# Scratch-column filler instructions added to the Pool normalisation and the Vector statistics of a gated cross-attention + FFN kernel

A Trainium2 kernel in raw Bass, reviewed for correctness before it was run.

## The reference

~~~python
import numpy as np
import jax
import jax.numpy as jnp
def _softmax(x, axis=-1):
    return jax.nn.softmax(x, axis=axis)
def _gelu(x):
    return jax.nn.gelu(x, approximate=True)
def _silu(x):
    return jax.nn.silu(x)
def _sigmoid(x):
    return jax.nn.sigmoid(x)
def _layernorm(x, axis=-1, eps=1e-05):
    m = jnp.mean(x, axis=axis, keepdims=True)
    v = jnp.var(x, axis=axis, keepdims=True)
    return (x - m) / jnp.sqrt(v + eps)
def _scatter_add(tgt, idx, src, axis=0):
    return tgt.at[idx].add(src)
def _segment_sum(src, seg, n):
    return jax.ops.segment_sum(src, seg, n)
kernel_name = 'mk_flamingo_gated_d1_seqx_r2_d109e3'
def setup_inputs(seed: int=0):
    np.random.seed(seed)
    _w = jnp.asarray
    def _rec_inputs():
        import jax
        import jax.numpy as jnp
        _rk = jax.random.key(seed)
        x = -0.000125 + 0.9999 * jax.random.normal(jax.random.fold_in(_rk, 1), (8, 512, 2048), jnp.float32)
        _lenS = 512 - jax.random.randint(jax.random.fold_in(_rk, 7), (8,), 0, max(1, 512 // 4) + 1, jnp.int32)
        _lenS2 = 512 - jax.random.randint(jax.random.fold_in(_rk, 8), (8,), 0, max(1, 512 // 4) + 1, jnp.int32)
        _ctx_4096P = jax.random.normal(jax.random.fold_in(_rk, 11), (8, 16, 2048), jnp.float32)
        _ctx_4096c = jax.random.dirichlet(jax.random.fold_in(_rk, 511), 0.3 * jnp.ones((16,), jnp.float32), (8, 512))
        _ctx_4096t = jnp.einsum('bsk,bkd->bsd', _ctx_4096c, _ctx_4096P)
        _ctx_4096t = _ctx_4096t * jax.lax.rsqrt(jnp.mean(jnp.square(_ctx_4096t)) + 1e-12) * 0.953939
        ctx_4096 = -1.52775e-05 + 0.999936 * (_ctx_4096t + 0.3 * jax.random.normal(jax.random.fold_in(_rk, 611), (8, 512, 2048), jnp.float32))
        _validS = jnp.arange(512)[None, :] < _lenS[:, None]
        _validS2 = jnp.arange(512)[None, :] < _lenS2[:, None]
        _causal = jnp.tril(jnp.ones((512, 512), dtype=bool))
        mask_Bx1x4096_ff1 = jnp.where(jnp.ones((8, 1, 2048), dtype=bool), 1.0, 0.0).astype(jnp.float32)
        _g = jax.random.normal(jax.random.fold_in(_rk, 9001), (2, 1), jnp.float32)
        _g = jnp.sign(_g) * jnp.maximum(jnp.abs(_g), 1.0) + (_g == 0) * 1.0
        g_xattn = _g[0]
        g_ffn = _g[1]
        return (x, ctx_4096, mask_Bx1x4096_ff1, g_xattn, g_ffn)
    x, ctx_4096, mask_Bx1x4096_ff1, g_xattn, g_ffn = _rec_inputs()
    def _L0_xattn_setup():
        import jax, jax.numpy as jnp
        import numpy as np
        W = 128
        H = 8
        D = 512
        DK = D // 2
        def _to_patches(x):
            b, d, s = x.shape
            np_ = s // W
            return x.reshape(b, d, np_, W).transpose(0, 2, 1, 3).reshape(b * np_, d, W)
        key = jax.random.key(seed)
        ks = jax.random.split(key, 10)
        B, S = (8, 2048)
        qk = jax.random.normal(ks[0], (B, D, S), dtype=jnp.float32)
        v = jax.random.normal(ks[1], (B, D, S), dtype=jnp.float32)
        masks = jnp.ones((B, 1, S), dtype=jnp.float32)
        sc = 1.0 / np.sqrt(D)
        Wq = jax.random.normal(ks[2], (DK, D), dtype=jnp.float32) * sc
        bq = jnp.zeros((DK,), dtype=jnp.float32)
        Wk = jax.random.normal(ks[3], (DK, D), dtype=jnp.float32) * sc
        bk = jnp.zeros((DK,), dtype=jnp.float32)
        Wv = jax.random.normal(ks[4], (DK, D), dtype=jnp.float32) * sc
        bv = jnp.zeros((DK,), dtype=jnp.float32)
        Wo = jax.random.normal(ks[5], (D, DK), dtype=jnp.float32) * (1.0 / np.sqrt(DK))
        bo = jnp.zeros((D,), dtype=jnp.float32)
        return dict(qk=qk, v=v, masks=masks, Wq=Wq, bq=bq, Wk=Wk, bk=bk, Wv=Wv, bv=bv, Wo=Wo, bo=bo)
    _L0_xattn_all = _L0_xattn_setup()
    _L0_xattn_in = {k: v for k, v in _L0_xattn_all.items() if k in ('Wq', 'bq', 'Wk', 'bk', 'Wv', 'bv', 'Wo', 'bo')}
    del _L0_xattn_all
    def _L0_ffn_setup():
        import jax, jax.numpy as jnp
        import numpy as np
        N_STREAMS = 4
        DIM = 512
        SINKHORN_ITERS = 50
        SINKHORN_TAU = 0.1
        RMS_EPS = 1.1920929e-07
        def sinkhorn_log(logits, num_iters=SINKHORN_ITERS, tau=SINKHORN_TAU):
            Z = logits / tau
            u0 = jnp.zeros(Z.shape[:-1], Z.dtype)
            v0 = jnp.zeros_like(u0)
            def step(carry, _):
                u, v = carry
                u = -jax.nn.logsumexp(Z + v[..., None, :], axis=-1)
                v = -jax.nn.logsumexp(Z + u[..., :, None], axis=-2)
                return ((u, v), None)
            (u, v), _ = jax.lax.scan(step, (u0, v0), None, length=num_iters)
            return jnp.exp(Z + u[..., :, None] + v[..., None, :])
        key = jax.random.key(seed)
        ks = jax.random.split(key, 6)
        B, T = (4, 1024)
        n, C = (N_STREAMS, DIM)
        wd = n * C
        x = jax.random.normal(ks[0], (B, T, wd), dtype=jnp.float32)
        W_res = 0.01 * jax.random.normal(ks[1], (n * n, wd), dtype=jnp.float32)
        W_pre = 0.01 * jax.random.normal(ks[2], (n, wd), dtype=jnp.float32)
        W_post = 0.01 * jax.random.normal(ks[3], (n, wd), dtype=jnp.float32)
        H_res_base = jnp.full((n, n), -0.5, dtype=jnp.float32)
        H_res_base = H_res_base.at[jnp.arange(n), jnp.arange(n)].set(0.0)
        H_pre_base = jnp.zeros((n,), dtype=jnp.float32).at[0].set(1.0)
        H_post_base = jnp.zeros((n,), dtype=jnp.float32)
        gate = jnp.array([5.0], dtype=jnp.float32)
        W_branch = 1.0 / np.sqrt(C) * jax.random.normal(ks[4], (C, C), dtype=jnp.float32)
        return {'x': x, 'W_res': W_res, 'W_pre': W_pre, 'W_post': W_post, 'H_res_base': H_res_base, 'H_pre_base': H_pre_base, 'H_post_base': H_post_base, 'gate': gate, 'W_branch': W_branch}
    _L0_ffn_all = _L0_ffn_setup()
    _L0_ffn_in = {k: v for k, v in _L0_ffn_all.items() if k in ('W_res', 'W_pre', 'W_post', 'H_res_base', 'H_pre_base', 'H_post_base', 'gate', 'W_branch')}
    del _L0_ffn_all
    return {'x': x, 'ctx_4096': ctx_4096, 'mask_Bx1x4096_ff1': mask_Bx1x4096_ff1, 'g_xattn': g_xattn, 'g_ffn': g_ffn, 'L0_xattn_Wq': _L0_xattn_in['Wq'], 'L0_xattn_bq': _L0_xattn_in['bq'], 'L0_xattn_Wk': _L0_xattn_in['Wk'], 'L0_xattn_bk': _L0_xattn_in['bk'], 'L0_xattn_Wv': _L0_xattn_in['Wv'], 'L0_xattn_bv': _L0_xattn_in['bv'], 'L0_xattn_Wo': _L0_xattn_in['Wo'], 'L0_xattn_bo': _L0_xattn_in['bo'], 'L0_ffn_W_res': _L0_ffn_in['W_res'], 'L0_ffn_W_pre': _L0_ffn_in['W_pre'], 'L0_ffn_W_post': _L0_ffn_in['W_post'], 'L0_ffn_H_res_base': _L0_ffn_in['H_res_base'], 'L0_ffn_H_pre_base': _L0_ffn_in['H_pre_base'], 'L0_ffn_H_post_base': _L0_ffn_in['H_post_base'], 'L0_ffn_gate': _L0_ffn_in['gate'], 'L0_ffn_W_branch': _L0_ffn_in['W_branch']}
def reference(x, ctx_4096, mask_Bx1x4096_ff1, g_xattn, g_ffn, L0_xattn_Wq, L0_xattn_bq, L0_xattn_Wk, L0_xattn_bk, L0_xattn_Wv, L0_xattn_bv, L0_xattn_Wo, L0_xattn_bo, L0_ffn_W_res, L0_ffn_W_pre, L0_ffn_W_post, L0_ffn_H_res_base, L0_ffn_H_pre_base, L0_ffn_H_post_base, L0_ffn_gate, L0_ffn_W_branch):
    import jax
    import jax.numpy as jnp
    def _L0_xattn_ref(qk, v, masks, Wq, bq, Wk, bk, Wv, bv, Wo, bo):
        import jax, jax.numpy as jnp
        import numpy as np
        W = 128
        H = 8
        D = 512
        DK = D // 2
        def _to_patches(x):
            b, d, s = x.shape
            np_ = s // W
            return x.reshape(b, d, np_, W).transpose(0, 2, 1, 3).reshape(b * np_, d, W)
        B, _, S = qk.shape
        np_ = S // W
        qp = _to_patches(qk)
        vp = _to_patches(v)
        mp = _to_patches(masks)
        q = jnp.einsum('ed,bdw->bew', Wq, qp) + bq[:, None]
        k = jnp.einsum('ed,bdw->bew', Wk, qp) + bk[:, None]
        val = jnp.einsum('ed,bdw->bew', Wv, vp) + bv[:, None]
        BN = q.shape[0]
        dh = DK // H
        qh = q.reshape(BN, H, dh, W)
        kh = k.reshape(BN, H, dh, W)
        vh = val.reshape(BN, H, dh, W)
        scores = jnp.einsum('bhdi,bhdj->bhij', qh, kh) / jnp.sqrt(jnp.asarray(dh, qh.dtype))
        scores = jnp.where(mp[:, :, None, :] > 0, scores, jnp.asarray(-1000000000.0, scores.dtype))
        attn = jax.nn.softmax(scores, axis=-1)
        o = jnp.einsum('bhij,bhdj->bhdi', attn, vh).reshape(BN, DK, W)
        o = jax.nn.gelu(o, approximate=False)
        out = jnp.einsum('de,bew->bdw', Wo, o) + bo[:, None]
        out = out.reshape(B, np_, D, W).transpose(0, 2, 1, 3).reshape(B, D, S)
        out = out * masks
        return out
    def _L0_ffn_ref(x, W_res, W_pre, W_post, H_res_base, H_pre_base, H_post_base, gate, W_branch):
        import jax, jax.numpy as jnp
        import numpy as np
        N_STREAMS = 4
        DIM = 512
        SINKHORN_ITERS = 50
        SINKHORN_TAU = 0.1
        RMS_EPS = 1.1920929e-07
        def sinkhorn_log(logits, num_iters=SINKHORN_ITERS, tau=SINKHORN_TAU):
            Z = logits / tau
            u0 = jnp.zeros(Z.shape[:-1], Z.dtype)
            v0 = jnp.zeros_like(u0)
            def step(carry, _):
                u, v = carry
                u = -jax.nn.logsumexp(Z + v[..., None, :], axis=-1)
                v = -jax.nn.logsumexp(Z + u[..., :, None], axis=-2)
                return ((u, v), None)
            (u, v), _ = jax.lax.scan(step, (u0, v0), None, length=num_iters)
            return jnp.exp(Z + u[..., :, None] + v[..., None, :])
        B, T, nC = x.shape
        n = N_STREAMS
        C = nC // n
        x_norm = x * jax.lax.rsqrt(jnp.mean(x * x, axis=-1, keepdims=True) + RMS_EPS)
        H_res_logits = (x_norm @ W_res.T).reshape(B, T, n, n) + H_res_base
        H_pre_logits = x_norm @ W_pre.T + H_pre_base
        H_post_logits = x_norm @ W_post.T + H_post_base
        H_res = sinkhorn_log(H_res_logits)
        H_pre = jax.nn.softmax(H_pre_logits, axis=-1)
        H_post = jax.nn.softmax(H_post_logits, axis=-1)
        g = jax.nn.sigmoid(gate)[0]
        I = jnp.eye(n, dtype=H_res.dtype)
        H_res = (1.0 - g) * I + g * H_res
        x_streams = x.reshape(B, T, n, C)
        x_pre = jnp.einsum('btnc,btn->btc', x_streams, H_pre)
        y = x_pre @ W_branch
        x_mixed = jnp.einsum('btij,btjc->btic', H_res, x_streams)
        y_distributed = jnp.einsum('btc,btn->btnc', y, H_post)
        return (x_mixed + y_distributed).reshape(B, T, nC)
    x = x + jnp.tanh(g_xattn[0]) * _L0_xattn_ref(_layernorm(x, axis=-1), ctx_4096, mask_Bx1x4096_ff1, L0_xattn_Wq, L0_xattn_bq, L0_xattn_Wk, L0_xattn_bk, L0_xattn_Wv, L0_xattn_bv, L0_xattn_Wo, L0_xattn_bo)
    x = x + jnp.tanh(g_ffn[0]) * _L0_ffn_ref(_layernorm(x, axis=-1), L0_ffn_W_res, L0_ffn_W_pre, L0_ffn_W_post, L0_ffn_H_res_base, L0_ffn_H_pre_base, L0_ffn_H_post_base, L0_ffn_gate, L0_ffn_W_branch)
    return x
_drawn_inputs = setup_inputs
def setup_inputs(seed=0):
    import zlib
    import numpy as np
    out = dict(_drawn_inputs(seed))
    spreads = {'L0_xattn_bq': (0.0, 0.8),
     'L0_xattn_bk': (0.0, 0.8),
     'L0_xattn_bv': (0.0, 0.1),
     'L0_xattn_bo': (0.0, 0.1),
     'L0_ffn_H_post_base': (0.0, 0.642)}
    factors = {}
    for name, (base, spread) in spreads.items():
        noise = np.random.default_rng([zlib.crc32(name.encode()), seed]).standard_normal(out[name].shape)
        drawn = base * np.exp(spread * noise) if base else spread * noise
        out[name] = jnp.asarray(drawn.astype(out[name].dtype))
    for name, factor in factors.items():
        out[name] = (out[name] * factor).astype(out[name].dtype)
    return out
~~~

## The kernel before

This version passed the check below.

Parts that the change does not touch are left out, as marked.

~~~python
from contextlib import ExitStack
import concourse.bass as bass
from concourse import mybir
F32 = mybir.dt.float32
BF16 = mybir.dt.bfloat16
ALU = mybir.AluOpType
ACT = mybir.ActivationFunctionType
AX = mybir.AxisListType
P = 128
B, D, S = 8, 512, 2048
W = 128
HEADS, DH = 8, 32
E = HEADS * DH
DT = D // P
ET = E // P
HPT = P // DH
CH = 2 * W
NC = S // CH
WPC = CH // W
UNITS = S // W * ET
UPC = UNITS // NC
WO_COLS = 512
NW = S // WO_COLS
SCALE = float(DH) ** -0.5
NEG = -float(2 ** 30)
LN_EPS = 1e-5
RMS_EPS = 1.1920929e-07
N = 4
C = S // N
NL = 32
ITERS = 50
TAU = 0.1
SEG = 10
BD = 16 * 2 * HPT
PROJ = 3 * NC
USES = PROJ + DT * NW
SC = S // P
RETURNS = range(SEG, ITERS, SEG)
SMALL = 10 + 3 * len(RETURNS)
DVE_ATT = 6
DVE_FFN = 343
# ... lines 42 to 57 left out
def program(nc, x, ctx4, mask_bc, mask_t, gates, wq_t, bq, wk_t, bk, wv_t, bv, wo_t, bo, wf_t, base,
            w_branch, ident, stack_i, eye4, out):
    with ExitStack() as ctx:
        def sb(name, shape, dt=F32):
            return ctx.enter_context(nc.sbuf_tensor(name, shape, dt))
        def ps(name):
            return ctx.enter_context(nc.psum_tensor(name, [P, 512], F32))
        def sem(name):
            return ctx.enter_context(nc.semaphore(name))
        xa = sb("xa", [P, DT, S])
        xb = sb("xb", [P, DT, S])
        ctx_sb = sb("ctx_sb", [P, 2, DT, CH])
        xn = sb("xn", [P, 2, DT, CH])
        q_sb = sb("q_sb", [P, 2, ET, CH])
        k_sb = sb("k_sb", [P, 2, ET, CH])
        q_bd = sb("q_bd", [P, 2, ET, WPC, HPT, W])
        k_bd = sb("k_bd", [P, 2, ET, WPC, HPT, W])
        v_t = sb("v_t", [P, 2, WPC, E])
        probs = sb("probs", [P, 2, HPT * W])
        o_sb = sb("o_sb", [P, ET, S])
        maskbc = sb("maskbc", [P, S])
        neg_row = sb("neg_row", [1, S], BF16)
        maskt = sb("maskt", [P, S // W])
        key_bias = sb("key_bias", [P, S // W])
        wq = sb("wq", [P, DT, E])
        wk = sb("wk", [P, DT, E])
        wv = sb("wv", [P, DT, E])
        wo = sb("wo", [P, ET, D])
        wb = sb("wb", [P, C // P, C])
        wf = sb("wf", [P, SC, NL])
        bq_sb = sb("bq_sb", [P, ET])
        bk_sb = sb("bk_sb", [P, ET])
        bv_sb = sb("bv_sb", [P, E])
        bo_sb = sb("bo_sb", [P, DT])
        base_sb = sb("base_sb", [P, NL])
        id_sb = sb("id_sb", [P, P])
        sti = sb("sti", [P, NL])
        eye_sb = sb("eye_sb", [P, N * N])
        eye_g = sb("eye_g", [P, N * N])
        gate_sb = sb("gate_sb", [P, 3])
        gt = sb("gt", [P, 8])
        ones = sb("ones", [P, P])
        ones_bf = sb("ones_bf", [1, P], BF16)
        eps_sb = sb("eps_sb", [P, 1])
        csum = sb("csum", [P, NL])
        bn_a = sb("bn_a", [P, DT, 4, 6])
        mv_a = sb("mv_a", [P, DT, 2])
        ra = sb("ra", [P, 5, DT])
        negm = sb("negm", [P, 2, HPT])
        lnden = sb("lnden", [P, 2, P])
        rden = sb("rden", [P, 2, P])
        bn_b = sb("bn_b", [P, DT, 4, 6])
        mv_b = sb("mv_b", [P, DT, 2])
        rb = sb("rb", [P, 8, DT])
        xt_sb = sb("xt_sb", [P, 2, DT * P])
        wo_tmp = xt_sb
        logit = sb("logit", [P, DT, NL])
        soft = sb("soft", [P, DT, 2, N])
        smx = sb("smx", [P, DT * N])
        sln = sb("sln", [P, DT * N])
        zl = sb("zl", [P, DT, N, N])
        ke = sb("ke", [P, DT, N, N])
        kp = sb("kp", [P, DT, N, N])
        sa = sb("sa", [P, DT, N])
        sv = sb("sv", [P, DT, N])
        ssum = sb("ssum", [P, DT * N])
        cmat = sb("cmat", [P, DT, N, N])
        ccon = sb("ccon", [P, DT, N])
        pre = sb("pre", [P, DT, N])
        post = sb("post", [P, DT, N])
        xpre = sb("xpre", [P, C])
        xpt = sb("xpt", [P, C])
        lgs = xpt
        otile = sb("otile", [P, N, C])
        pr = [ps("pr0"), ps("pr1")]
        s_ps = ps("s_ps")
        st_ps = [ps("st0"), ps("st1")]
        av_ps = ps("av_ps")
# ... lines 136 to 142 left out
        maskt_loaded = sem("maskt_loaded")
        zeroed = sem("zeroed")
        consts_ready = sem("consts_ready")
        csum_full = sem("csum_full")
        gates_act = sem("gates_act")
        setup_done = sem("setup_done")
        var_ready = sem("var_ready")
        rs_act = sem("rs_act")
# ... lines 151 to 189 left out
        WEIGHTS = [
# ... lines 191 to 196 left out
        T_STEP = 2
        LG_STEP = SC // T_STEP
        SOFT_STEP = LG_STEP + 2
        SINK_STEP = SOFT_STEP + 1
        SINK_PER_STEP = 5
        OUT_STEP = 24
        STEPS = UNITS + 2
        block = ctx.enter_context(nc.Block())
        @block.sync
        def _(sp):
# ... lines 207 to 215 left out
                sp.dma_start(maskt[:], mask_t[bass.ds(b, 1)].rearrange("o p w -> (o p) w")).then_inc(maskt_loaded, 16)
            def body(b, more):
                for c in range(NC):
                    sp.wait_ge(qk_ready, b * (2 * NC) + 2 * c + 2)
                    for src, dst in ((q_sb, q_bd), (k_sb, k_bd)):
                        for h in range(HPT):
                            rows = slice(h * DH, (h + 1) * DH)
                            sp.dma_start(dst[rows, c % 2].rearrange("p t w h i -> p (t w) h i")[:, :, h, :],
                                         src[rows, c % 2].rearrange("p t (w i) -> p (t w) i", w=WPC)
                                         ).then_inc(bd_loaded[c % 2], 16)
                    if c + 2 < NC:
                        sp.wait_ge(proj_full, b * USES + 3 * c + 3)
                        load_ctx(b, c + 2)
                if more:
                    sp.wait_ge(proj_full, b * USES + PROJ)
                    load_ctx(b + 1, 0)
                    load_ctx(b + 1, 1)
                    for t in range(DT):
                        sp.wait_ge(x1_added, b * (DT * NW) + NW * (t + 1))
                        load_x(b + 1, t)
                    sp.wait_ge(wo_read, (b + 1) * (DT * NW))
                    load_masks(b + 1)
            for t in range(DT):
                load_x(0, t)
            load_ctx(0, 0)
            load_ctx(0, 1)
            load_masks(0)
            with sp.Fori(0, B - 1) as b:
                body(b, True)
            body(B - 1, False)
        @block.gpsimd
        def _(pool):
            pool.memset(q_bd[:], 0.0).then_inc(zeroed, 1)
            pool.memset(k_bd[:], 0.0).then_inc(zeroed, 1)
            def normalize(b, c):
                if c == 0:
                    pool.wait_ge(xstat_ready, b + 1)
                if c >= 2:
                    pool.wait_ge(proj_full, b * USES + 3 * (c - 2) + 2)
                for t in range(DT):
                    ins = nc.gpsimd.tensor_scalar(xn[:, c % 2, t, :], xa[:, t, c * CH:(c + 1) * CH],
                                                  ra[:, 2, t:t + 1], ra[:, 4, t:t + 1], ALU.mult, ALU.add)
                ins.then_inc(xn_ready, 1)
            def add_attention(b, t, w):
                n = t * NW + w
                pool.wait_ge(wo_read, b * (DT * NW) + n + 1)
                nc.gpsimd.tensor_tensor(xb[:, t, w * WO_COLS:(w + 1) * WO_COLS],
                                        xa[:, t, w * WO_COLS:(w + 1) * WO_COLS],
                                        wo_tmp[:, n % 2, :], ALU.add).then_inc(x1_added, 1)
            def store(bf, t):
                pool.wait_ge(out_ready, bf * DT + t + 1)
                pool.dma_start(outr[bass.ds(bf, 1), t].rearrange("o p s -> (o p) s"),
                               otile[:].rearrange("p n c -> p (n c)")).then_inc(out_stored, 16)
            def body(b, att, ffn):
                if att:
                    for c in range(NC):
                        normalize(b, c)
                if ffn:
                    for t in range(DT):
                        store(b - 1, t)
                if att:
                    for t in range(DT):
                        for w in range(NW):
                            add_attention(b, t, w)
            body(0, True, False)
            with pool.Fori(1, B) as b:
                body(b, True, True)
            body(B, False, True)
            pool.wait_ge(out_stored, 16 * DT * B)
        @block.tensor
        def _(pe):
            def pr_free(b, n):
                if n < 2:
                    pe.wait_ge(wo_read, b * (DT * NW))
                elif n < 3 * NC + 2:
                    c, kind = divmod(n - 2, 3)
                    if kind < 2:
                        pe.wait_ge(qk_ready, b * (2 * NC) + 2 * c + kind + 1)
                    else:
                        pe.wait_ge(v_ready, b * NC + c + 1)
                else:
                    pe.wait_ge(wo_read, b * (DT * NW) + n - 2 - 3 * NC + 1)
            def project(b, c, kind, first):
                n = 3 * c + kind
# ... lines 300 to 302 left out
                if kind < 2:
                    pe.wait_ge(xn_ready, b * NC + c + 1)
                    w = (wq, wk)[kind]
                    for et in range(ET):
# ... lines 307 to 309 left out
                else:
                    pe.wait_ge(ctx_loaded[c % 2], b * (8 * NC) + 16 * (c // 2 + 1))
                    for w in range(WPC):
                        for t in range(DT):
# ... lines 314 to 320 left out
            def scores(b, u, first):
                c, w, et = place(u)
                if u % UPC == 0:
                    pe.wait_ge(bd_loaded[c % 2], b * (BD * NC // 2) + BD * (c // 2 + 1))
                if u == 0:
                    pe.wait_ge(mask_ready, b + 1)
                if not (first and u == 0):
                    pe.wait_ge(max_done, b * UNITS + u)
                win = slice(w * W, (w + 1) * W)
                nc.tensor.matmul(s_ps[:], q_sb[:, c % 2, et, win],
# ... lines 331 to 335 left out
            def scores_t(b, u, first):
                c, w, et = place(u)
                if not (first and u < 2):
                    pe.wait_ge(exp_done, b * UNITS + u - 1)
                win = slice(w * W, (w + 1) * W)
                bank = st_ps[u % 2]
                nc.tensor.matmul(bank[:], k_sb[:, c % 2, et, win],
                                 q_bd[:, c % 2, et, w].rearrange("p h i -> p (h i)"), start=True, stop=False)
                pe.wait_ge(max_done, b * UNITS + u + 1)
                for h in range(HPT):
                    ins = nc.tensor.matmul(bank[:, h * W:(h + 1) * W],
# ... lines 347 to 349 left out
            def values(b, u, first):
                c, w, et = place(u)
                pe.wait_ge(exp_done, b * UNITS + u + 1)
                if u % UPC == 0:
                    pe.wait_ge(v_ready, b * NC + c + 1)
                if not (first and u == 0):
                    pe.wait_ge(o_done, b * UNITS + u)
                for h in range(HPT):
                    rows = slice(h * DH, (h + 1) * DH)
# ... lines 359 to 365 left out
            def output(b, t, w):
                n = PROJ + t * NW + w
                pr_free(b, n)
                if t == 0:
                    pe.wait_ge(gelu_done, b * (ET * NW) + ET * (w + 1))
                for et in range(ET):
                    ins = nc.tensor.matmul(pr[n % 2][:], wo[:, et, t * P:(t + 1) * P],
# ... lines 373 to 375 left out
            def transpose_x(bf, k):
                if k == 0:
                    pe.wait_ge(x1_added, (bf + 1) * (DT * NW))
                else:
                    pe.wait_ge(t_copied, bf * SC + k)
                for t in range(DT):
                    ins = nc.tensor.transpose(f0[:, t * P:(t + 1) * P], xb[:, t, k * P:(k + 1) * P], id_sb[:])
                ins.then_inc(t_full, 1)
            def logits(bf, k):
                pe.wait_ge(t_copied, bf * SC + k + 1)
                g = k % 4
                nc.tensor.matmul(f1[g * NL:(g + 1) * NL, :], wf[:, k, :], xt_sb[:, k % 2, :],
                                 start=(k < 4), stop=(k >= SC - 4)).then_inc(lg_full, 1)
            def select(bf):
                pe.wait_ge(lg_copied, bf + 1)
                pe.wait_ge(t_copied, (bf + 1) * SC)
                for t in range(DT):
                    ins = nc.tensor.matmul(f0[:, t * NL:(t + 1) * NL], lgs[:, t * P:(t + 1) * P], sti[:],
                                           start=True, stop=True)
                ins.then_inc(sel_full, 1)
            def transpose_pre(bf, t):
                pe.wait_ge(xpre_ready, bf * DT + t + 1)
                if t:
                    pe.wait_ge(xt_copied, bf * DT + t)
                for j in range(C // P):
                    ins = nc.tensor.transpose(f0[:, j * P:(j + 1) * P], xpre[:, j * P:(j + 1) * P], id_sb[:])
                ins.then_inc(xt_full, 1)
            def branch(bf, t):
                pe.wait_ge(xt_copied, bf * DT + t + 1)
                if t:
                    pe.wait_ge(out_ready, bf * DT + t)
                for j in range(C // P):
                    ins = nc.tensor.matmul(f1[:], xpt[:, j * P:(j + 1) * P], wb[:, j, :],
                                           start=(j == 0), stop=(j == C // P - 1))
                ins.then_inc(y_full, 1)
            def body(b, att, ffn, first=False):
# ... lines 412 to 417 left out
                        if k < UNITS:
                            scores(b, k, first)
                        if 1 <= k <= UNITS:
                            scores_t(b, k - 1, first)
                        if k >= 2:
                            values(b, k - 2, first)
                        c, r = divmod(k, UPC)
                        if c + 1 < NC and r < 3:
                            project(b, c + 1, r, first)
                    if ffn:
                        for j in range(T_STEP * k, min(T_STEP * k + T_STEP, SC)):
                            transpose_x(bf, j)
                            if j:
                                logits(bf, j - 1)
                        if k == LG_STEP:
                            logits(bf, SC - 1)
                        if k == LG_STEP + 1:
                            select(bf)
                        t, r = divmod(k - OUT_STEP, 2)
                        if 0 <= t < DT:
                            if r == 0:
                                transpose_pre(bf, t)
                            else:
                                branch(bf, t)
                if att:
                    for t in range(DT):
                        for w in range(NW):
                            output(b, t, w)
            pe.wait_ge(w_loaded, 16 * len(WEIGHTS))
            pe.wait_ge(consts_ready, 2)
            for k in range(SC):
                ins = nc.tensor.matmul(f0[:, 0:NL], ones[:], wf[:, k, :], start=(k == 0), stop=(k == SC - 1))
            ins.then_inc(csum_full, 1)
            pe.wait_ge(setup_done, 1)
            pe.wait_ge(zeroed, 2)
            body(0, True, False, first=True)
            with pe.Fori(1, B) as b:
                body(b, True, True)
            body(B, False, True)
        @block.scalar
        def _(act):
            exp_k = (ke[:], zl[:], ACT.Exp, 1.0)
            ln_sum = (sln[:], ssum[:], ACT.Ln, 1.0)
            small_list = [(rb[:, 1, :], rb[:, 0, :], ACT.Ln, 1.0), (rb[:, 2, :], rb[:, 1, :], ACT.Exp, -0.5),
                          (rb[:, 1, :], rb[:, 4, :], ACT.Ln, 1.0), (rb[:, 2, :], rb[:, 1, :], ACT.Exp, -0.5),
                          (soft[:], soft[:], ACT.Exp, 1.0),
                          exp_k, ln_sum, exp_k, ln_sum, exp_k]
            a_t, v_t4 = (v[:].rearrange("p t i -> p (t i)") for v in (sa, sv))
            for _ in RETURNS:
                small_list += [(sln[:], v_t4, ACT.Ln, 1.0), (sln[:], a_t, ACT.Ln, 1.0), exp_k]
            small_at = {DT: 4, SOFT_STEP: 6}
            for it in RETURNS:
                k = SINK_STEP + (it - 1) // SINK_PER_STEP
                small_at[k] = small_at.get(k, 0) + 3
            def xstat(b):
                act.wait_ge(var_ready, b + 1)
                nc.scalar.activation(ra[:, 1, :], ra[:, 0, :], ACT.Ln).then_inc(rs_act, 1)
                act.wait_ge(rs_act, 2 * b + 1)
                nc.scalar.activation(ra[:, 3, :], ra[:, 1, :], ACT.Exp, scale=-0.5).then_inc(rs_act, 1)
            def read_qk(b, c, kind, first):
                n = 3 * c + kind
                act.wait_ge(proj_full, b * USES + n + 1)
                if not (first and c < 2):
                    act.wait_ge(st_full, b * UNITS + UPC * (c - 1))
                    if kind == 0:
                        act.wait_ge(s_full, b * UNITS + UPC * (c - 1))
                dst, bias = ((q_sb, bq_sb), (k_sb, bk_sb))[kind]
                for et in range(ET):
                    ins = nc.scalar.activation(dst[:, c % 2, et, :], pr[n % 2][:, et * CH:(et + 1) * CH],
# ... lines 487 to 572 left out
                            if r == 0:
                                copy_pre(bf, t)
                            else:
                                first_out(bf, t)
                if ffn:
                    assert small[0] == SMALL
                if att:
                    gelu(b)
                if ffn:
                    act.wait_ge(out_stored, (bf + 1) * (16 * DT))
            act.wait_ge(w_loaded, 16 * len(WEIGHTS))
            nc.scalar.activation(gt[:, 0:2], gate_sb[:, 0:2], ACT.Tanh).then_inc(gates_act, 1)
            nc.scalar.activation(gt[:, 4:5], gate_sb[:, 2:3], ACT.Exp, scale=-1.0).then_inc(gates_act, 1)
            act.wait_ge(setup_done, 1)
            body(0, True, False, first=True)
            with act.Fori(1, B) as b:
                body(b, True, True)
            body(B, False, True)
        @block.vector
        def _(dve):
            setup = Chain(dve, dve_setup, 7)
            ca = Chain(dve, dve_att, DVE_ATT)
            cf = Chain(dve, dve_ffn, DVE_FFN)
            def newton(chain, r, guess, value, work):
                chain.link(nc.vector.tensor_tensor(work, guess, guess, ALU.mult))
                chain.link(nc.vector.tensor_tensor(work, work, value, ALU.mult))
                chain.link(nc.vector.tensor_scalar(work, work, -0.5, 1.5, ALU.mult, ALU.add))
                chain.link(nc.vector.tensor_tensor(r, guess, work, ALU.mult))
            def xstat(b):
                for t in range(DT):
                    dve.wait_ge(x_loaded[t], 16 * b + 16)
                    for j in range(4):
                        ins = nc.vector.bn_stats(bn_a[:, t, j, :], xa[:, t, j * 512:(j + 1) * 512])
                ca.link(ins)
                for t in range(DT):
                    ins = nc.vector.bn_aggr(mv_a[:, t, :], bn_a[:, t].rearrange("p j s -> p (j s)"))
                ca.link(ins)
                nc.vector.tensor_scalar(ra[:, 0, :], mv_a[:, :, 1], LN_EPS, None, ALU.add).then_inc(var_ready, 1)
                dve.wait_ge(maskbc_loaded, 16 * b + 16)
                dve.wait_ge(maskt_loaded, 16 * b + 16)
                nc.vector.tensor_scalar(neg_row[:], maskbc[0:1, :], 0.0, NEG, ALU.is_le, ALU.mult)
                nc.vector.tensor_scalar(key_bias[:], maskt[:], 0.0, NEG * SCALE, ALU.is_le, ALU.mult
                                        ).then_inc(mask_ready, 1)
                dve.wait_ge(rs_act, 2 * b + 2)
                newton(ca, ra[:, 2, :], ra[:, 3, :], ra[:, 0, :], ra[:, 1, :])
                nc.vector.scalar_tensor_tensor(out=ra[:, 4, :], in0=mv_a[:, :, 0], scalar=-1.0, in1=ra[:, 2, :],
                                               op0=ALU.mult, op1=ALU.mult).then_inc(xstat_ready, 1)
            def read_v(b, c, first):
                n = 3 * c + 2
                dve.wait_ge(proj_full, b * USES + n + 1)
                if not (first and c < 2):
                    dve.wait_ge(av_full, b * UNITS + UPC * (c - 1))
                nc.vector.tensor_tensor(v_t[:, c % 2], pr[n % 2][:].rearrange("p (w e) -> p w e", w=WPC),
                                        bcast(bv_sb[:], 1, WPC), ALU.add).then_inc(v_ready, 1)
            def maximum(b, u, first):
                dve.wait_ge(s_full, b * UNITS + u + 1)
                if not (first and u < 2):
                    dve.wait_ge(st_full, b * UNITS + u - 1)
                nc.vector.tensor_reduce(negm[:, u % 2, :], s_ps[:].rearrange("p (h j) -> p h j", h=HPT),
                                        AX.X, ALU.max, negate=True).then_inc(max_done, 1)
            def divide(b, u):
                g, et = divmod(u, ET)
                dve.wait_ge(rden_done, b * UNITS + u + 1)
                if u == 0:
                    dve.wait_ge(proj_full, b * USES)
                nc.vector.tensor_tensor(o_sb[:, et, g * W:(g + 1) * W], av_ps[:, 0:W], rden[:, u % 2, :], ALU.mult
                                        ).then_inc(o_done, 1)
            def read_wo(b, t, w, first):
                n = t * NW + w
                dve.wait_ge(proj_full, b * USES + PROJ + n + 1)
                if not (first and n < 2):
                    dve.wait_ge(x1_added, b * (DT * NW) + n - 1)
                nc.vector.scalar_tensor_tensor(out=wo_tmp[:, n % 2, :], in0=pr[(PROJ + n) % 2][:],
                                               scalar=bo_sb[:, t:t + 1], in1=maskbc[:, w * WO_COLS:(w + 1) * WO_COLS],
                                               op0=ALU.add, op1=ALU.mult).then_inc(wo_read, 1)
            small = [0]
            def ask(bf, ins):
                small[0] += 1
                ins.then_inc(small_req, 1)
                dve.wait_ge(small_done, bf * SMALL + small[0])
            def stat_b(bf, t):
                if t == 0:
                    dve.wait_ge(x1_added, (bf + 1) * (DT * NW))
                for j in range(4):
                    ins = nc.vector.bn_stats(bn_b[:, t, j, :], xb[:, t, j * 512:(j + 1) * 512])
                cf.link(ins)
                cf.link(nc.vector.bn_aggr(mv_b[:, t, :], bn_b[:, t].rearrange("p j s -> p (j s)")))
            def stat_finish(bf):
                ask(bf, nc.vector.tensor_scalar(rb[:, 0, :], mv_b[:, :, 1], LN_EPS, None, ALU.add))
                ask(bf, nc.vector.tensor_scalar(rb[:, 7, :], mv_b[:, :, 0], -1.0, None, ALU.mult))
                newton(cf, rb[:, 3, :], rb[:, 2, :], rb[:, 0, :], rb[:, 1, :])
                cf.link(nc.vector.tensor_tensor(rb[:, 4, :], rb[:, 3, :], rb[:, 3, :], ALU.mult))
                cf.link(nc.vector.tensor_tensor(rb[:, 4, :], rb[:, 4, :], mv_b[:, :, 1], ALU.mult))
                ask(bf, nc.vector.tensor_scalar(rb[:, 4, :], rb[:, 4, :], RMS_EPS, None, ALU.add))
                ask(bf, nc.vector.tensor_tensor(rb[:, 6, :], rb[:, 7, :], rb[:, 3, :], ALU.mult))
                newton(cf, rb[:, 5, :], rb[:, 2, :], rb[:, 4, :], rb[:, 1, :])
                cf.link(nc.vector.tensor_tensor(rb[:, 5, :], rb[:, 5, :], rb[:, 3, :], ALU.mult))
            l_t = sln[:].rearrange("p (t i) -> p t i", t=DT)
            kcol = ke[:].rearrange("p t i j -> p t j i")
            zcol = zl[:].rearrange("p t i j -> p t j i")
            s_t = ssum[:].rearrange("p (t i) -> p t i", t=DT)
            m_t = smx[:].rearrange("p (t i) -> p t i", t=DT)
            def over_j(v):
                return bcast(v, 3, N)
            def over_i(v):
                return bcast(v, 2, N)
            def logits_and_softmax(bf):
                dve.wait_ge(sel_full, bf + 1)
                for t in range(DT):
                    ins = nc.vector.scalar_tensor_tensor(out=logit[:, t, :], in0=csum[:], scalar=rb[:, 7, t:t + 1],
                                                         in1=f0[:, t * NL:(t + 1) * NL], op0=ALU.mult, op1=ALU.add)
                cf.link(ins)
                for t in range(DT):
                    ins = nc.vector.scalar_tensor_tensor(out=logit[:, t, :], in0=logit[:, t, :],
                                                         scalar=rb[:, 5, t:t + 1], in1=base_sb[:],
                                                         op0=ALU.mult, op1=ALU.add)
                cf.link(ins)
                lpp = logit[:, :, N * N:N * N + 2 * N].rearrange("p t (k n) -> p t k n", k=2)
                m8 = kp[:].rearrange("p t i j -> p (t i j)")[:, 0:2 * DT].rearrange("p (t k) -> p t k", t=DT)
                cf.link(nc.vector.tensor_reduce(m8, lpp, AX.X, ALU.max))
                ask(bf, nc.vector.tensor_tensor(soft[:], lpp, bcast(m8, 3, N), ALU.subtract))
                cf.link(nc.vector.tensor_reduce(m8, soft[:], AX.X, ALU.add))
                cf.link(nc.vector.reciprocal(m8, m8))
                cf.link(nc.vector.tensor_tensor(soft[:], soft[:], bcast(m8, 3, N), ALU.mult))
# ... lines 697 to 701 left out
                for z, e in ((zl[:], ke[:]), (zcol, kcol)):
                    cf.link(nc.vector.tensor_reduce(m_t, z, AX.X, ALU.max))
                    ask(bf, nc.vector.tensor_tensor(z, z, bcast(m_t, 3, N), ALU.subtract))
                    ask(bf, nc.vector.tensor_reduce(s_t, e, AX.X, ALU.add))
                    less = nc.vector.tensor_tensor(z, z, bcast(l_t, 3, N), ALU.subtract)
                    if e is kcol:
# ... lines 708 to 710 left out
            def sinkhorn(bf, it):
                kpc = kp[:].rearrange("p t i j -> p t j i")
                if it % SEG == 1:
                    cf.link(nc.vector.tensor_reduce(s_t, ke[:], AX.X, ALU.add))
                else:
                    cf.link(nc.vector.tensor_tensor(kp[:], ke[:], over_i(sv[:]), ALU.mult))
                    cf.link(nc.vector.tensor_reduce(s_t, kp[:], AX.X, ALU.add))
                cf.link(nc.vector.reciprocal(sa[:], s_t))
                cf.link(nc.vector.tensor_tensor(kp[:], ke[:], over_j(sa[:]), ALU.mult))
                cf.link(nc.vector.tensor_reduce(s_t, kpc, AX.X, ALU.add))
                made = nc.vector.reciprocal(sv[:], s_t)
                if it % SEG or it == ITERS - 1:
                    cf.link(made)
                else:
                    ask(bf, made)
                    ask(bf, nc.vector.tensor_tensor(zl[:], zl[:], over_i(l_t), ALU.add))
                    ask(bf, nc.vector.tensor_tensor(zl[:], zl[:], over_j(l_t), ALU.add))
            def coefficients(bf):
                cf.link(nc.vector.tensor_tensor(kp[:], ke[:], over_j(sa[:]), ALU.mult))
                cf.link(nc.vector.tensor_tensor(kp[:], kp[:], over_i(sv[:]), ALU.mult))
                flat = kp[:].rearrange("p t i j -> p t (i j)")
                cf.link(nc.vector.tensor_scalar(flat, flat, gt[:, 2:3], None, ALU.mult))
                cf.link(nc.vector.tensor_tensor(flat, flat, bcast(eye_g[:], 1, DT), ALU.add))
                cf.link(nc.vector.tensor_scalar(flat, flat, gt[:, 1:2], None, ALU.mult))
                cf.link(nc.vector.tensor_reduce(s_t, kp[:], AX.X, ALU.add))
                cf.link(nc.vector.tensor_tensor(ccon[:], s_t, bcast(rb[:, 6, :], 2, N), ALU.mult))
                cf.link(nc.vector.tensor_tensor(flat, flat, bcast(rb[:, 3, :], 2, N * N), ALU.mult))
                nc.vector.tensor_tensor(cmat[:].rearrange("p t i j -> p t (i j)"), flat, bcast(eye_sb[:], 1, DT),
                                        ALU.add).then_inc(coef_ready, 1)
                dve.wait_ge(coef_ready, 2 * bf + 2)
            def make_xpre(bf, t):
                dve.wait_ge(xp_first, bf * DT + t + 1)
                for n in range(1, N):
                    ins = nc.vector.scalar_tensor_tensor(out=xpre[:], in0=xb[:, t, n * C:(n + 1) * C],
                                                         scalar=pre[:, t, n:n + 1], in1=xpre[:],
                                                         op0=ALU.mult, op1=ALU.add)
                    if n < N - 1:
                        cf.link(ins)
                ins.then_inc(xpre_ready, 1)
            def make_out(bf, t):
                for j in range(1, N):
                    for i in range(N):
                        if j == 1:
                            dve.wait_ge(acc_ready, bf * (DT * N) + t * N + i + 1)
                        ins = nc.vector.scalar_tensor_tensor(out=otile[:, i, :], in0=xb[:, t, j * C:(j + 1) * C],
                                                             scalar=cmat[:, t, i, j:j + 1], in1=otile[:, i, :],
                                                             op0=ALU.mult, op1=ALU.add)
                    cf.link(ins)
                dve.wait_ge(y_full, bf * DT + t + 1)
                for i in range(N):
                    ins = nc.vector.scalar_tensor_tensor(out=otile[:, i, :], in0=f1[:], scalar=post[:, t, i:i + 1],
                                                         in1=otile[:, i, :], op0=ALU.mult, op1=ALU.add)
                ins.then_inc(out_ready, 1)
            def body(b, att, ffn, first=False):
# ... lines 765 to 786 left out
                        if k == SOFT_STEP:
                            logits_and_softmax(bf)
                        if k >= SINK_STEP:
                            i0 = 1 + SINK_PER_STEP * (k - SINK_STEP)
                            for it in range(i0, min(i0 + SINK_PER_STEP, ITERS)):
                                sinkhorn(bf, it)
                            if i0 < ITERS <= i0 + SINK_PER_STEP:
                                coefficients(bf)
                        t, r = divmod(k - OUT_STEP, 2)
                        if r == 1 and 0 <= t + 1 < DT and t >= -1:
                            make_xpre(bf, t + 1)
                        if r == 1 and 0 <= t < DT:
                            make_out(bf, t)
                if ffn:
                    cf.end()
                if att:
                    for t in range(DT):
                        for w in range(NW):
                            read_wo(b, t, w, first)
                    ca.end()
            nc.vector.memset(ones[:], 1.0).then_inc(consts_ready, 1)
            nc.vector.memset(ones_bf[:], 1.0).then_inc(consts_ready, 1)
            dve.wait_ge(w_loaded, 16 * len(WEIGHTS))
            dve.wait_ge(csum_full, 1)
            setup.link(nc.vector.tensor_copy(csum[:], f0[:, 0:NL]))
            dve.wait_ge(gates_act, 2)
            setup.link(nc.vector.tensor_scalar(gt[:, 5:6], gt[:, 4:5], 1.0, None, ALU.add))
            setup.link(nc.vector.reciprocal(gt[:, 2:3], gt[:, 5:6]))
            setup.link(nc.vector.tensor_scalar(gt[:, 3:4], gt[:, 2:3], -1.0, 1.0, ALU.mult, ALU.add))
            setup.link(nc.vector.tensor_scalar(eye_g[:], eye_sb[:], gt[:, 3:4], None, ALU.mult))
            setup.link(nc.vector.tensor_scalar(wo[:].rearrange("p t e -> p (t e)"),
                                               wo[:].rearrange("p t e -> p (t e)"), gt[:, 0:1], None, ALU.mult))
            setup.link(nc.vector.tensor_scalar(bo_sb[:], bo_sb[:], gt[:, 0:1], None, ALU.mult))
            setup.end()
            nc.vector.memset(eps_sb[:], LN_EPS).then_inc(setup_done, 1)
            body(0, True, False, first=True)
            with dve.Fori(1, B) as b:
                body(b, True, True)
            body(B, False, True)
_OUTS = [((B, D, S), "float32")]
def kernel(x, ctx_4096, mask_Bx1x4096_ff1, g_xattn, g_ffn, L0_xattn_Wq, L0_xattn_bq, L0_xattn_Wk, L0_xattn_bk,
           L0_xattn_Wv, L0_xattn_bv, L0_xattn_Wo, L0_xattn_bo, L0_ffn_W_res, L0_ffn_W_pre, L0_ffn_W_post,
           L0_ffn_H_res_base, L0_ffn_H_pre_base, L0_ffn_H_post_base, L0_ffn_gate, L0_ffn_W_branch):
    import numpy as np
    import concourse.bacc as _bacc
    from concourse import mybir as _mybir
    from concourse.bass_utils import run_bass_kernel_spmd as _run
    A = np.asarray
    def rows(v):
        return np.broadcast_to(A(v).reshape(1, -1), (P, A(v).size))
    mask = A(mask_Bx1x4096_ff1)[:, 0, :]
    pad = np.zeros((NL - N * N - 2 * N, S), np.float32)
    ordered = [
        A(x), A(ctx_4096), mask, mask.reshape(B, S // W, W).transpose(0, 2, 1),
        np.concatenate([rows(g_xattn), rows(g_ffn), rows(L0_ffn_gate)], axis=1),
        A(L0_xattn_Wq).T, A(L0_xattn_bq).reshape(ET, P).T, A(L0_xattn_Wk).T, A(L0_xattn_bk).reshape(ET, P).T,
        A(L0_xattn_Wv).T, rows(L0_xattn_bv), A(L0_xattn_Wo).T, A(L0_xattn_bo).reshape(DT, P).T,
        np.concatenate([A(L0_ffn_W_res), A(L0_ffn_W_pre), A(L0_ffn_W_post), pad], axis=0).T,
        np.concatenate([rows(L0_ffn_H_res_base), rows(L0_ffn_H_pre_base), rows(L0_ffn_H_post_base),
                        np.zeros((P, NL - N * N - 2 * N), np.float32)], axis=1),
        A(L0_ffn_W_branch), np.eye(P, dtype=np.float32), np.tile(np.eye(NL, dtype=np.float32), (4, 1)),
        rows(np.eye(N, dtype=np.float32)),
    ]
    nc = _bacc.Bacc("TRN2", target_bir_lowering=False, num_devices=1)
    arrays, args = {}, []
    for i, a in enumerate(ordered):
        a = np.ascontiguousarray(a)
        arrays[f"in_{i}_dram"] = a
        args.append(nc.dram_tensor(f"in_{i}_dram", a.shape, _mybir.dt.from_np(a.dtype), kind="ExternalInput").ap())
    for i, (shape, dtype) in enumerate(_OUTS):
        dt = _mybir.dt.from_np(np.dtype(dtype))
        args.append(nc.dram_tensor(f"out_{i}_dram", shape, dt, kind="ExternalOutput").ap())
# ... lines 859 to 862 left out
~~~

## The change

The unused `eps_sb` tile becomes a four-column scratch tile `spare`. Vector issues a one-column `memset` between each group of `bn_stats` and the `bn_aggr` that consumes it. Pool issues a one-column `tensor_tensor` between its waits and the `tensor_scalar` instructions that take their scalars from `ra`. Each engine writes its own column, Pool's input column is zeroed once at the start under the `zeroed` semaphore, and no result depends on the scratch values.

~~~diff
--- before.py
+++ after.py
@@ -97,9 +97,9 @@
         gate_sb = sb("gate_sb", [P, 3])
         gt = sb("gt", [P, 8])
         ones = sb("ones", [P, P])
         ones_bf = sb("ones_bf", [1, P], BF16)
-        eps_sb = sb("eps_sb", [P, 1])
+        spare = sb("spare", [P, 4])
         csum = sb("csum", [P, NL])
         bn_a = sb("bn_a", [P, DT, 4, 6])
         mv_a = sb("mv_a", [P, DT, 2])
         ra = sb("ra", [P, 5, DT])
@@ -246,13 +246,16 @@
         @block.gpsimd
         def _(pool):
             pool.memset(q_bd[:], 0.0).then_inc(zeroed, 1)
             pool.memset(k_bd[:], 0.0).then_inc(zeroed, 1)
+            pool.memset(spare[:, 2:3], 0.0).then_inc(zeroed, 1)
+            pool.wait_ge(zeroed, 3)
             def normalize(b, c):
                 if c == 0:
                     pool.wait_ge(xstat_ready, b + 1)
                 if c >= 2:
                     pool.wait_ge(proj_full, b * USES + 3 * (c - 2) + 2)
+                nc.gpsimd.tensor_tensor(spare[:, 1:2], spare[:, 2:3], spare[:, 2:3], ALU.add)
                 for t in range(DT):
                     ins = nc.gpsimd.tensor_scalar(xn[:, c % 2, t, :], xa[:, t, c * CH:(c + 1) * CH],
                                                   ra[:, 2, t:t + 1], ra[:, 4, t:t + 1], ALU.mult, ALU.add)
                 ins.then_inc(xn_ready, 1)
@@ -448,9 +451,9 @@
             for k in range(SC):
                 ins = nc.tensor.matmul(f0[:, 0:NL], ones[:], wf[:, k, :], start=(k == 0), stop=(k == SC - 1))
             ins.then_inc(csum_full, 1)
             pe.wait_ge(setup_done, 1)
-            pe.wait_ge(zeroed, 2)
+            pe.wait_ge(zeroed, 3)
             body(0, True, False, first=True)
             with pe.Fori(1, B) as b:
                 body(b, True, True)
             body(B, False, True)
@@ -603,8 +606,9 @@
                     dve.wait_ge(x_loaded[t], 16 * b + 16)
                     for j in range(4):
                         ins = nc.vector.bn_stats(bn_a[:, t, j, :], xa[:, t, j * 512:(j + 1) * 512])
                 ca.link(ins)
+                nc.vector.memset(spare[:, 0:1], 0.0)
                 for t in range(DT):
                     ins = nc.vector.bn_aggr(mv_a[:, t, :], bn_a[:, t].rearrange("p j s -> p (j s)"))
                 ca.link(ins)
                 nc.vector.tensor_scalar(ra[:, 0, :], mv_a[:, :, 1], LN_EPS, None, ALU.add).then_inc(var_ready, 1)
@@ -655,8 +659,9 @@
                     dve.wait_ge(x1_added, (bf + 1) * (DT * NW))
                 for j in range(4):
                     ins = nc.vector.bn_stats(bn_b[:, t, j, :], xb[:, t, j * 512:(j + 1) * 512])
                 cf.link(ins)
+                nc.vector.memset(spare[:, 0:1], 0.0)
                 cf.link(nc.vector.bn_aggr(mv_b[:, t, :], bn_b[:, t].rearrange("p j s -> p (j s)")))
             def stat_finish(bf):
                 ask(bf, nc.vector.tensor_scalar(rb[:, 0, :], mv_b[:, :, 1], LN_EPS, None, ALU.add))
                 ask(bf, nc.vector.tensor_scalar(rb[:, 7, :], mv_b[:, :, 0], -1.0, None, ALU.mult))
@@ -817,9 +822,9 @@
             setup.link(nc.vector.tensor_scalar(wo[:].rearrange("p t e -> p (t e)"),
                                                wo[:].rearrange("p t e -> p (t e)"), gt[:, 0:1], None, ALU.mult))
             setup.link(nc.vector.tensor_scalar(bo_sb[:], bo_sb[:], gt[:, 0:1], None, ALU.mult))
             setup.end()
-            nc.vector.memset(eps_sb[:], LN_EPS).then_inc(setup_done, 1)
+            nc.vector.memset(spare[:, 0:1], 0.0).then_inc(setup_done, 1)
             body(0, True, False, first=True)
             with dve.Fori(1, B) as b:
                 body(b, True, True)
             body(B, False, True)
~~~

## The check

The check is the build for the chip, then a run in the instruction-level simulator with its race detector on. The run must end, and the outputs must be finite and agree with the reference within bounds. The ways it can end:

A. it passes
B. a data race: two accesses to the same memory (SBUF, PSUM or DRAM) that nothing orders, a PSUM bank conflict among them
C. a semaphore race: a wait that different increments can meet, or an increment or clear that is not ordered with a wait and can change what the wait sees
D. deadlock or hang: instructions wait on each other for ever, whether the build finds the cycle, the simulator stops, or the run times out
E. NaN or inf turns up in an output or on the way
F. wrong values: finite, but they differ from the reference by more than the check allows
G. a read of memory that was never written or still holds another tile's data, or an access out of bounds
H. the build refuses the kernel: no space, an operand or instruction that the hardware rules do not allow, or a check of the builder such as low-precision accumulation
I. the chip stops the program with an error

## The review, before the run

**1. Pool's repeated write of `spare[:, 1:2]` (least trusted).**
`normalize(b, c)` runs for c = 0..7 and writes the same column each time. Neither this instruction nor a wait orders one trip's write after the previous one.
- At c = 1 there is no wait at all.
- At c = 2 the wait is `proj_full >= b*USES + 2`. It implies `xn_ready` for c = 0 only, so the c = 1 write is not covered by a semaphore. The same lag of one holds up to c = 7.

These are write-after-write pairs on one engine, over the same 128 partitions, and nothing ever reads the column. The Trainium skill's "GPSIMD Engine Reference" says core k serves partitions 16k..16k+15 of every instruction. Its hazard is a read of partitions that a different core wrote. Here each core overwrites only its own partitions, in queue order.

The kernel already relies on ordered completion within Pool: only the last of four `tensor_scalar` instructions carries `ins.then_inc(xn_ready, 1)`, yet the PE reads all four slices. A detector that demands a semaphore for every same-engine write pair would report this place. The visible code holds no precedent on Pool or Vector to settle it.

**2. Pool's read of `spare[:, 2:3]`.**
It is written once by `pool.memset(spare[:, 2:3], 0.0).then_inc(zeroed, 1)`. `pool.wait_ge(zeroed, 3)` follows before any `normalize`, so the read-after-write is ordered and the bytes are initialised. Both inputs are the same read-only column and the output is a different one.

**3. Vector's writes of `spare[:, 0:1]`.**
There are three sites.
- The setup memset increments `setup_done`. The next scratch write is in `xstat(0)`, after `ca.link(ins)` has waited on a later `bn_stats`, so the setup memset has finished.
- In `xstat`, the memset is followed by four `bn_aggr` instructions and `ca.link(ins)`.
- In `stat_b`, it is followed by `cf.link(nc.vector.bn_aggr(...))`.

Later completions cover earlier ones. The old code already depends on this, since one link covers 16 `bn_stats`. Successive memsets are therefore ordered, whichever way `xstat` and `stat_b` follow one another.

**4. Vector against Pool.**
Columns 0, 1 and 2 are disjoint 4-byte words per partition. Vector touches 0; Pool writes 1 and reads 2. Existing double buffers such as `negm[:, u % 2, :]` already need tracking finer than a whole tensor.

**5. Semaphore counts.**
- `zeroed` receives exactly three increments, all outside the loops. Pool and PE both wait for 3, which is reachable only with all three memsets done.
- SP writes `q_bd`/`k_bd` only after `qk_ready`, which follows PE work that began after the `zeroed` wait.
- `setup_done` still gets one increment.
- The fillers are not linked. `DVE_ATT = 6` still equals two statistics links plus four in `newton`; the `cf` sequence behind `DVE_FFN = 343` is untouched.
- `var_ready`, `xstat_ready`, `xn_ready` and `small_req` are unchanged.

**6. Deadlock.**
The one new wait is on Pool's own three preceding memsets, which depend on nothing. No cycle is added.

**7. Space.**
The listed SBUF tiles sum to about 206.1 KiB per partition, against roughly 208 KiB usable. `spare` adds 12 bytes over `eps_sb`, or none if slots are padded to 32 bytes. It fits.

**8. Operands.**
All new operands are fp32 `[128, 1]` slices in SBUF, starting at partition 0 on 4-byte boundaries. Pool touches no PSUM. `memset` and `tensor_tensor` with add are already used on these engines.

**9. Remaining `eps_sb` users.**
In the visible code its only use was the setup memset; every epsilon is the immediate `LN_EPS` or `RMS_EPS`. A use in the omitted lines would have had to appear in the diff.

**10. Numerics.**
No output depends on `spare`. Its values are 0 and 0 + 0, so no NaN or inf arises. Column 3 is never written or read. `bn_a`, `mv_a`, `ra` and `xn` keep their producers and waits.

Every suspicion closes on a line of code except item 1, which rests on in-order writes within one engine.

Chances: A 0.66, B 0.27, C 0.01, D 0.01, E 0.005, F 0.01, G 0.01, H 0.02, I 0.005.

Forecast: A

## The result

The version failed with a data race.

~~~text
RaceCondition: Single-core race (core 0)
WRITE(spare) without proper synchronization with prior op WRITE(spare) which is Pool instruction #9, but this WRITE is only synchronized with Pool instructions through #7.
Prior Instruction I-359 :  PL TensorTensor wait:S[xstat_ready]>=1 out=[dt.float32@spare_set+1:[[4, 128], [1, 1]]] in=[dt.float32@spare_set+2:[[4, 128], [1, 1]], dt.float32@spare_set+2:[[4, 128], [1, 1]]] op=AluOpType.add 
Current Instruction I-364 :  PL TensorTensor out=[dt.float32@spare_set+1:[[4, 128], [1, 1]]] in=[dt.float32@spare_set+2:[[4, 128], [1, 1]], dt.float32@spare_set+2:[[4, 128], [1, 1]]] op=AluOpType.add 
~~~

## The repair

A later version passed the same check. Against the failing version:

~~~diff
--- before.py
+++ after.py
@@ -92,19 +92,19 @@
         base_sb = sb("base_sb", [P, NL])
         id_sb = sb("id_sb", [P, P])
         sti = sb("sti", [P, NL])
         eye_sb = sb("eye_sb", [P, N * N])
         eye_g = sb("eye_g", [P, N * N])
         gate_sb = sb("gate_sb", [P, 3])
         gt = sb("gt", [P, 8])
         ones = sb("ones", [P, P])
         ones_bf = sb("ones_bf", [1, P], BF16)
-        spare = sb("spare", [P, 4])
+        spare = sb("spare", [P, 4 + NC])
         csum = sb("csum", [P, NL])
         bn_a = sb("bn_a", [P, DT, 4, 6])
         mv_a = sb("mv_a", [P, DT, 2])
         ra = sb("ra", [P, 5, DT])
         negm = sb("negm", [P, 2, HPT])
         lnden = sb("lnden", [P, 2, P])
         rden = sb("rden", [P, 2, P])
         bn_b = sb("bn_b", [P, DT, 4, 6])
         mv_b = sb("mv_b", [P, DT, 2])
@@ -248,19 +248,19 @@
             pool.memset(q_bd[:], 0.0).then_inc(zeroed, 1)
             pool.memset(k_bd[:], 0.0).then_inc(zeroed, 1)
             pool.memset(spare[:, 2:3], 0.0).then_inc(zeroed, 1)
             pool.wait_ge(zeroed, 3)
             def normalize(b, c):
                 if c == 0:
                     pool.wait_ge(xstat_ready, b + 1)
                 if c >= 2:
                     pool.wait_ge(proj_full, b * USES + 3 * (c - 2) + 2)
-                nc.gpsimd.tensor_tensor(spare[:, 1:2], spare[:, 2:3], spare[:, 2:3], ALU.add)
+                nc.gpsimd.tensor_tensor(spare[:, 4 + c:5 + c], spare[:, 2:3], spare[:, 2:3], ALU.add)
                 for t in range(DT):
                     ins = nc.gpsimd.tensor_scalar(xn[:, c % 2, t, :], xa[:, t, c * CH:(c + 1) * CH],
                                                   ra[:, 2, t:t + 1], ra[:, 4, t:t + 1], ALU.mult, ALU.add)
                 ins.then_inc(xn_ready, 1)
             def add_attention(b, t, w):
                 n = t * NW + w
                 pool.wait_ge(wo_read, b * (DT * NW) + n + 1)
                 nc.gpsimd.tensor_tensor(xb[:, t, w * WO_COLS:(w + 1) * WO_COLS],
                                         xa[:, t, w * WO_COLS:(w + 1) * WO_COLS],
~~~

## Which parts matter

Each of these was run through the same check:

- only the part of the repair at lines 101 to 101 (from `spare = sb("spare", [P, 4])`) of the failing version: failed with a data race, as before
- only the part of the repair at lines 257 to 257 (from `nc.gpsimd.tensor_tensor(spare[:, 1:2], spare[:, 2:3], spare[:, 2:3], A`) of the failing version: was refused by the build ("IndexError: slice (Some(4), Some(5), None) for dimension 1 is out of range [0, 4] for [128, 4] /   line 246, in program: @block.gpsimd /   line 283, in _: body(0, True, False)")

## Why

The fault is one added line in `normalize`:

`nc.gpsimd.tensor_tensor(spare[:, 1:2], spare[:, 2:3], spare[:, 2:3], ALU.add)`

It writes the same column on every call. `body` calls `normalize(b, c)` for c = 0..7, since NC = 2048 / 256 = 8. Consecutive calls therefore make a write-after-write pair on `spare[:, 1:2]`.

The tool's two instructions can be placed by counting. I-359 carries `wait:S[xstat_ready]>=1`, which only the `if c == 0` branch emits, and the value b + 1 = 1 gives b = 0. It is followed by the DT = 4 `tensor_scalar` instructions, I-360 to I-363. I-364 is the next filler, at c = 1.

I-364 has no wait, because neither `if c == 0` nor `if c >= 2` applies. Pool has waited on nothing since I-359 that proves I-359 finished. The last semaphore that covers Pool's own earlier work is `pool.wait_ge(zeroed, 3)`, met by the three memsets. That fits "only synchronized with Pool instructions through #7" against prior "#9". How the tool numbers Pool instructions is not shown, so matching #7 to the last memset is an inference.

Queue order on Pool does not count as ordering between these two writes for this detector. It wants a semaphore that the earlier instruction, or a later compute instruction on that engine (not a DMA or a nop), has raised and that the second writer has waited for, directly or through other engines, or an explicit drain between the two.

The next pairs look no better. At c = 2 the wait is `proj_full` ≥ 2, which implies `xn_ready` ≥ 1 and so covers c = 0 but not c = 1. The same lag of one holds up to c = 7. No run shows whether these pairs would be reported too, because the tool names one pair.

The repair makes the destination `spare[:, 4 + c:5 + c]`, columns 4 to 11, one per chunk, and widens the tile to 4 + NC = 12. Inside one trip no column is written twice.

Across trips, column 4 + c is written again in the next b. By then Pool has passed the `wo_read` waits in `add_attention`. Those follow `proj_full` counts that the PE raises after its `xn_ready` waits for every chunk. So the second write is ordered after the first by semaphores that already existed.

The part runs separate the two lines. The wider tile alone fails with the same race. The new index alone is refused by the build, with an IndexError for the slice 4 to 5 of a width-4 dimension. The index is the cure and the width makes room for it. Within the checker's rule this removes the unordered pairs; no value changes, since nothing reads the filler's column.

The other edits of the failing version play no part. The Vector memsets of `spare[:, 0:1]` each precede a `ca.link` or `cf.link`, and they pass unchanged in the repaired version. So do the `zeroed` count of 3 and the read of `spare[:, 2:3]`.

A smaller change may suffice (not run): alternate between columns 1 and 3 with `c % 2`, inside the old width. The write at c would then meet the one at c - 2, which the existing `proj_full` wait covers.

## On a chip

No harm to results is to be expected: both writes store 0 + 0 in a column that nothing reads, so their order cannot reach an output. This rests on the code; the Trainium skill's "GPSIMD Engine Reference" says consecutive Pool instructions do not synchronise the cores, but the hazard it gives is a read of partitions that a different core wrote, and here each core overwrites only its own.

## The review in hindsight

The review found the exact place, called it least trusted, and wrote "At c = 1 there is no wait at all." It also said a detector that demands a semaphore for every same-engine write pair would report it. It named the cause and chose another letter, giving B 0.27.

The step that went wrong is the use made of "The kernel already relies on ordered completion within Pool: only the last of four `tensor_scalar` instructions carries `ins.then_inc(xn_ready, 1)`". That shows that a waiter on a later Pool instruction may count earlier ones as done. I-364 waits on nothing, so the rule gives it no cover. The review carried a fact about what a signal covers over to an instruction that receives no signal.

It then treated "no precedent on Pool or Vector" as neutral. In the visible Pool and Vector code of the version that passed, repeated writes to one place have a wait or a `link` between them: `newton` links each step, `make_out` links after each j, and `xn[:, c % 2]` is rewritten from c = 2 on only behind the `proj_full` wait. The new Pool line was the exception.

The clearing of the Vector memsets, the `zeroed` counts and the space was right, as the repaired version bears out.

## What to carry to other kernels

When an instruction with a dummy or scratch destination goes into a loop, check its write against its own previous write, even if nobody reads the result. Under this race detector, program order on Pool did not order two writes of hand-synchronised code; look for a wait before the second that covers the first. (The accumulating matmuls of one group, as in `branch`, passed with no wait between them, so this is not shown for the Tensor engine.) An increment on a later instruction of the same compute engine (not a DMA or a nop) tells of earlier ones only to an engine that waits on it, directly or through other engines. If the existing waits lag by one or more trips, give the scratch enough separate slots that reuse falls behind a wait that covers the earlier write.
